# A change to a kernel

A Trainium2 kernel in raw Bass. Each change is traced through the code before it is run; then its result is given, and at the end why.

## The inputs

From the reference program:

~~~python
kernel_name = 'mk_xattn_seq_d2_seqx_r4_1b2e32'
~~~

The reference program's inputs, by name, type and shape:

~~~text
x: float32 [16, 128, 512]
ctx_2048: float32 [16, 128, 512]
mask_BxS2_ik0: int32 [16, 128]
mask_Bx1xSxS2_ff0: float32 [16, 1, 128, 128]
L0_xattn_q_w: float32 [512, 512]
L0_xattn_q_b: float32 [512]
L0_xattn_kv_w: float32 [512, 1024]
L0_xattn_kv_b: float32 [1024]
L0_xattn_out_w: float32 [512, 512]
L0_xattn_out_b: float32 [512]
L0_xattn_postnorm_w: float32 [512]
L0_xattn_mlp_w1: float32 [512, 2048]
L0_xattn_mlp_b1: float32 [2048]
L0_xattn_mlp_w2: float32 [2048, 512]
L0_xattn_mlp_b2: float32 [512]
L1_xattn_Wq: float32 [512, 512]
L1_xattn_bq: float32 [512]
L1_xattn_Wk: float32 [512, 128]
L1_xattn_bk: float32 [128]
L1_xattn_Wv: float32 [512, 128]
L1_xattn_bv: float32 [128]
L1_xattn_Wo: float32 [512, 512]
L1_xattn_bo: float32 [512]
L1_xattn_gamma: float32 [512]
L1_xattn_beta: float32 [512]
~~~

## The kernel

This version passes the check below. Parts that the changes do not touch are left out, as marked.

~~~python
from contextlib import ExitStack
import concourse.bass as bass
from concourse import mybir
F32 = mybir.dt.float32
F32R = mybir.dt.float32r
I32 = mybir.dt.int32
ALU = mybir.AluOpType
ACT = mybir.ActivationFunctionType
AX = mybir.AxisListType
B, R, H = 16, 128, 512
P = 128
KC = H // P
FF = 4 * H
FC = FF // P
EPS = 1e-6
HEADS0, DH0 = 16, 32
HEADS1, KV1, DH1 = 32, 8, 16
GROUPS1 = HEADS1 // KV1
NEWTON = 3
FAR = 3.4028234e38
NEG = -1e30
SB = 4
RC = 2
ROUNDS = KC // RC
HALVES = ("hi", "lo")
PASSES = ((0, 0), (0, 1), (1, 0))
class Walk:
    def __init__(self, per_step):
        self.per_step, self.n, self.it, self.steps = per_step, dict.fromkeys(per_step, 0), None, 0
    def enter(self, it, steps):
        self.it, self.steps, self.entered = it, steps, dict(self.n)
    def leave(self, iterations):
        for name, per in self.per_step.items():
# ... lines 34 to 36 left out
        self.it = None
    def so_far(self, name, slots=1, slot=0):
        before = (self.n[name] - slot + slots - 1) // slots
# ... lines 40 to 43 left out
    def use(self, name, slots=1):
        slot = self.n[name] % slots
        before = self.so_far(name, slots, slot)
# ... lines 47 to 52 left out
class Staging:
# ... lines 54 to 56 left out
        self.first = [sum(len(part) for part in parts[:n]) for n in range(len(parts) + 1)]
# ... lines 58 to 61 left out
        self.hi = top.enter_context(nc.semaphore("staged_hi"))
        self.split = top.enter_context(nc.semaphore("staged_split"))
# ... lines 64 to 72 left out
    def splits(self, u):
        return sum(unit[2] for unit in self.units[:u])
    def load(self, sp, u):
        before = self.sharing(u)[:-1]
        if before:
            sp.wait_ge(self.split, self.splits(before[-1] + 1))
        for parts, cols, frm in self.units[u][1]:
            to = self.view(u)[parts]
            sp.dma_start(to if cols is None else to[:, :, cols], frm).then_inc(self.loaded[self.slot(u)], 16)
    def prefetched(self, n):
        return range(self.first[n], min(self.first[n] + self.SLOTS, self.first[n + 1]))
    def take_hi(self, nc, act, u, targets):
        act.wait_ge(self.loaded[self.slot(u)], self.loads(u))
        for view, (hi, _) in targets:
            nc.scalar.activation(hi, view(self.view(u)), ACT.Copy).then_inc(self.hi, 1)
    def take_lo(self, nc, dve, u, targets):
        for n, (view, (hi, lo)) in enumerate(targets):
            dve.wait_ge(self.hi, self.splits(u) + n + 1)
            nc.vector.tensor_tensor(lo, view(self.view(u)), hi.bitcast(F32), ALU.subtract)\
                .then_inc(self.split, 1)
def whole(staged):
    return staged
def split_product(nc, out, stationary, moving, chunks, first=True, last=True):
    for k in range(chunks):
        for a, b in PASSES:
            mm = nc.tensor.matmul(out, stationary(a, k), moving(b, k),
                                  start=first and k == 0 and (a, b) == PASSES[0],
                                  stop=last and k == chunks - 1 and (a, b) == PASSES[-1])
    return mm
def xattn_kernel(nc, x, ctx_rows, key_mask, add_mask, q_w0, q_b0, kv_w0, kv_b0, out_w0, out_b0, post_w0,
                 w1, b1, w2, b2, Wq, bq, Wk, bk, Wv, bv, Wo, bo, gamma, beta, out):
    with ExitStack() as top:
        ident = top.enter_context(nc.sbuf_tensor("ident", [P, P], F32))
        kept_n = nc.dram_tensor("kept_n", [B, P, KC, R], F32, kind="Internal").ap()
        kept_y = nc.dram_tensor("kept_y", [B, R, H], F32, kind="Internal").ap()
        kept_c = nc.dram_tensor("kept_c", [B, 2, P, KC, R], F32, kind="Internal").ap()
        kept = (kept_n, kept_y, kept_c)
        n_in = top.enter_context(nc.sbuf_tensor("n_in", [P, KC, 2 * R], F32))
        y_rows = [top.enter_context(nc.sbuf_tensor(f"y_rows{i}", [P, H], F32)) for i in range(2)]
        sems = {name: [top.enter_context(nc.semaphore(f"{name}{i}")) for i in range(2)]
                for name in ("n_stored", "y_stored", "c_stored", "y_loaded")}
        sems["n_loaded"] = top.enter_context(nc.semaphore("n_loaded"))
        handed = (kept, n_in, y_rows, sems)
        S = [top.enter_context(nc.psum_tensor(f"S{j}", [P, 512], F32)) for j in range(SB)]
        J = [top.enter_context(nc.psum_tensor(f"J{j}", [P, 512], F32)) for j in range(2)]
        O = top.enter_context(nc.psum_tensor("O", [P, 512], F32))
        T = top.enter_context(nc.psum_tensor("T", [P, 512], F32))
        banks = (S, J, O, T)
        every = slice(0, P)
        half = [slice(2 * u, 2 * u + 2) for u in range(FC // 2)]
        part0 = [(H, [(every, None, by_chunk(q_w0)[:, half[u]])], 1) for u in range(2)]
        part0 += [(2 * H, [(every, None, by_chunk(kv_w0)[:, k:k + 1])], 2) for k in range(KC)]
        part0 += [(H, [(every, None, by_chunk(out_w0)[:, half[u]])], 1) for u in range(2)]
        part1 = []
        for u in range(FC // 2):
            part1 += [(2 * P, [(every, None, by_chunk(w1)[:, :, u * 2 * P:(u + 1) * 2 * P])], 1),
                      (H, [(every, None, by_chunk(w2)[:, half[u]])], 1)]
        KW1 = KV1 * DH1
        o_rows = Wo.rearrange("(g c d) n -> g d c n", c=GROUPS1, d=DH1)
        part2 = [(H, [(every, None, by_chunk(Wq)[:, half[u]])], 1) for u in range(2)]
        part2 += [(2 * KW1, [(every, slice(0, KW1), by_chunk(Wk)), (every, slice(KW1, 2 * KW1), by_chunk(Wv))], 1)]
        part2 += [(H, [(slice(DH1 * g, DH1 * (g + 1)), None, o_rows[g][:, half[u]]) for g in range(KV1)], 1)
                  for u in range(2)]
        staging = Staging(nc, top, [part0, part1, part2], 6)
# ... lines 137 to 144 stand in the diff
def engine_ops(**own):
    assert set(own) <= set(OPS)
    return dict.fromkeys(OPS, lambda *_: None) | own
def attention(nc, top, staging, L, ident, handed, banks, x, ctx_rows, mask, q_b, kv_b, o_b,
              norm_w, norm_b, out):
    S, J, O, T = banks
    (kept_n, kept_y, kept_c), n_in, y_rows, sems = handed
    st = ExitStack()
    def sb(name, shape, dt=F32):
        return st.enter_context(nc.sbuf_tensor(f"{name}_{L}", shape, dt))
    def sem(name):
        return top.enter_context(nc.semaphore(f"{name}_{L}"))
    keys = 2 * R if L == 0 else R
    per_bank = 512 // keys
    scale = 1.0 / DH0 if L == 0 else float(DH1) ** -0.5
    KW, KW1 = H, KV1 * DH1
    KINDS = (0, 1) if L == 0 else (1,)
    with st:
        wq = [sb(f"wq{h}", [P, KC, H], F32R) for h in HALVES]
        wo = [sb(f"wo{h}", [P, KC, H], F32R) for h in HALVES]
        if L == 0:
            wk = [sb(f"wk{h}", [P, KC, KW], F32R) for h in HALVES]
            wv = [sb(f"wv{h}", [P, KC, KW], F32R) for h in HALVES]
        else:
            wc = [sb(f"wc{h}", [P, KC, 2 * KW1], F32R) for h in HALVES]
        bq_all = sb("bq_all", [P, H])
        bo_all = sb("bo_all", [P, H])
        nw_all = sb("nw_all", [P, H])
# ... lines 173 to 178 left out
            nb_all = sb("nb_all", [P, H])
            bc_all = sb("bc_all", [P, 2 * KW1])
            parity = sb("parity", [P, 2])
            cT = [[sb(f"cT{i}{h}", [P, KC, R], F32R) for h in HALVES] for i in range(2)]
            natural_rows = [{1: y_rows[i][:, :]} for i in range(2)]
        resid = [sb(f"resid{i}", [P, H]) for i in range(2)]
        hT = [sb(f"hT{h}", [P, KC, len(KINDS), R], F32R) for h in HALVES]
        of_kind = {kind: n for n, kind in enumerate(KINDS)}
        Qn = sb("Qn", [P, H])
        QT = [[sb(f"QT{i}{h}", [P, KC, R], F32R) for h in HALVES] for i in range(2)]
# ... lines 189 to 195 left out
            Cn = sb("Cn", [P, KW1])
# ... lines 197 to 199 left out
        pr = [sb(f"pr{i}", [P, SB, 512]) for i in range(2)]
        nmax = [sb(f"nmax{i}", [P, SB * per_bank]) for i in range(2)]
        den = [sb(f"den{i}", [P, SB * per_bank]) for i in range(2)]
        rec = [sb(f"rec{i}", [P, SB * per_bank]) for i in range(2)]
        pT = sb("pT", [P, SB, 512])
        aT = [[sb(f"aT{i}{h}", [P, KC, R], F32R) for h in HALVES] for i in range(1 + L)]
        res = sb("res", [P, H])
        nrm = sb("nrm", [P, H])
        stat = sb("stat", [P, 16])
        if L == 1:
            three_halves = sb("three_halves", [P, 1])
            fin = [sb(f"fin{i}", [P, H]) for i in range(2)]
        consts_loaded, zeroed, prepared = map(sem, ("consts_loaded", "zeroed", "prepared"))
# ... lines 213 to 217 left out
            rows_loaded = sems["y_loaded"]
            c_loaded = [sem(f"c_loaded{i}") for i in range(2)]
            parity_ready, c_hi = sem("parity_ready"), sem("c_hi")
        mask_loaded = [sem(f"mask_loaded{i}") for i in range(2)]
        stored = [sem(f"stored{i}") for i in range(2)]
# ... lines 223 to 229 left out
            sem, ("resid_ready", "madd_ready", "hT_hi", "bank_seen", "p_ready", "rec_ready", "normed",
                  "aT_hi", "q_hi", "k_hi", "summed", "squared", "small", "guess_ready", "newton",
                  "root_ready", "nrm_ready", "scaled", "fin_ready"))
# ... lines 233 to 239 left out
        u0 = staging.first[2 * L]
        targets = {}
# ... lines 242 to 252 left out
        end = staging.first[2 * L + 1]
# ... lines 254 to 304 left out
            def exp(j):
                if behind:
                    do["exp"](b, s, 0, j)
# ... lines 308 to 435 left out
        with nc.Block() as block:
# ... lines 437 to 439 left out
                def load_rows(b, s):
                    if L == 0:
                        sp.dma_start(rows[s][:, 0, :], ctx_rows[b]).then_inc(rows_loaded[s], 16)
                        sp.dma_start(rows[s][:, 1, :], x[b]).then_inc(rows_loaded[s], 16)
                    else:
                        sp.dma_start(y_rows[s][:, :], kept_y[b]).then_inc(rows_loaded[s], 16)
                def load_mask(b, s):
                    if L == 0:
                        sp.dma_start(mrow[s][:, :], mask[b].partition_broadcast(P)).then_inc(mask_loaded[s], 16)
                    else:
                        sp.dma_start(madd[s][:, :], mask[b, 0]).then_inc(mask_loaded[s], 16)
                def load_context(b, s):
                    for h in range(2):
                        sp.dma_start(cT[s][h][:, :, :].bitcast(F32), kept_c[b, h]).then_inc(c_loaded[s], 16)
# ... lines 454 to 478 left out
                def turn(b, s, kind):
                    j, n = w.use("J", 2)
                    if kind == 0:
                        turned[:] = [(J_taken[j], n + 1)]
# ... lines 483 to 485 left out
                        sp.dma_start(kept_c[b, h], hT[h][:, :, 0, :].bitcast(F32)).then_inc(sems["c_stored"][s], 16)
# ... lines 487 to 489 left out
                def store(b, s):
                    sp.wait_ge(*finished[0])
                    sp.dma_start(kept_n[b], n_out[s][:, :, :]).then_inc(sems["n_stored"][s], 16)
# ... lines 493 to 515 left out
                        sp.wait_ge(sems["y_stored"][s], 16 * (B // 2))
                        sp.wait_ge(sems["c_stored"][s], 32 * (B // 2))
# ... lines 518 to 605 left out
                            act.wait_ge(sems["c_stored"][1 - s], m * 32)
# ... lines 607 to 609 left out
                def query(b, s):
                    w.use("J")
# ... lines 612 to 618 left out
                def context(b, s):
                    w.use("J")
                def value(b, s, kind):
                    w.use("J")
                def turn_query(b, s):
                    _, n = w.use("T")
                    act.wait_ge(T_full, n + 1)
                    nc.scalar.activation(QT[s][0][:, :, :], T[:, :].rearrange("p (k r) -> p k r", k=KC),
                                         ACT.Copy, scale=scale).then_inc(q_hi, 1)
# ... lines 628 to 636 left out
                def scores(b, s, r):
                    w.use("S")
# ... lines 639 to 650 left out
                def probs(b, s, r):
                    _, n = w.use("S")
                    for j in range(1, SB, 2):
                        act.wait_ge(S_full[j], n + 1)
                        nc.scalar.activation(pT[:, j, :], S[j][:, :], ACT.Copy).then_inc(S_taken[j], 1)
                def output(b, s):
                    j, n = w.use("J", 2)
                    if L == 0:
                        act.wait_ge(J_taken[j], n + 1)
                        nc.scalar.activation(nrm[:, :], res[:, :], ACT.Square, accum_out=stat[:, 0:1])\
                            .then_inc(squared, 1)
# ... lines 662 to 685 left out
                def turn(b, s, kind):
                    low[kind] = w.use("J", 2)
# ... lines 688 to 710 left out
                        def by_group(t):
                            return t[:, :].rearrange("p (g c d) -> p g c d", c=GROUPS1, d=DH1)
# ... lines 713 to 727 left out
                        def heads(t):
                            return t[:, KW1:2 * KW1].rearrange("p (m a d) -> p a m d", a=2, d=DH1)[:, a]
# ... lines 730 to 755 left out
                def scores(b, s, r):
                    _, scored[r] = w.use("S")
# ... lines 758 to 782 left out
                def probs(b, s, r):
                    _, n = w.use("S")
                    for j in range(0, SB, 2):
                        dve.wait_ge(S_full[j], n + 1)
                        nc.vector.tensor_copy(pT[:, j, :], S[j][:, :]).then_inc(S_taken[j], 1)
# ... lines 788 to 863 left out
            def _(pe):
# ... lines 865 to 915 left out
                def turn_context(b, s):
                    pe.wait_ge(*natural["context"])
                    j, n = w.use("J", 2)
                    natural["turned_context"] = (J_taken[j], n + 1)
                    pe.wait_ge(J_taken[j], n)
                    nc.tensor.transpose(J[j][:, 0:R], Cn[:, :], ident[:, :]).then_inc(J_full[j], 1)
# ... lines 922 to 924 left out
                def scores(b, s, r):
# ... lines 926 to 928 left out
                    for c in range(RC):
                        for qh, kh in PASSES:
                            for j in range(SB):
# ... lines 932 to 936 left out
                                if c == RC - 1 and (qh, kh) == PASSES[-1]:
                                    mm.then_inc(S_full[j], 1)
                turned = {}
                def probs(b, s, r):
# ... lines 941 to 943 left out
                    for j in range(SB):
# ... lines 945 to 950 left out
                        mm.then_inc(S_full[j], 1)
                def values(b, s, r):
                    _, n = w.use("O")
                    pe.wait_ge(O_taken, n)
                    for j in range(SB):
                        pe.wait_ge(S_taken[j], turned[r] + 1)
                    if L == 0:
                        for c in range(RC):
                            for kind in range(2):
                                for j in range(SB):
                                    head = 4 * (RC * r + c) + j
                                    at = (c * 2 + kind) * R
                                    mm = nc.tensor.matmul(O[32 * j:32 * (j + 1), c * R:(c + 1) * R],
                                                          V[s][:, kind, head * DH0:(head + 1) * DH0],
                                                          pT[:, j, at:at + R], start=kind == 0, stop=kind == 1)
                    else:
                        for a in range(2):
                            for j in range(SB):
                                mm = nc.tensor.matmul(O[32 * j:32 * (j + 1), 0:RC * R], V[s][:, j, a, :],
                                                      pT[:, j, a * RC * R:(a + 1) * RC * R],
                                                      start=a == 0, stop=a == 1)
                    mm.then_inc(O_full, 1)
                def output(b, s):
                    pe.wait_ge(O_taken, w.event("done") * ROUNDS)
                    j, n = w.use("J", 2)
                    pe.wait_ge(J_taken[j], n)
                    split_product(nc, J[j][:, :], lambda h, k: aT[s if L else 0][h][:, k, :], lambda h, k: wo[h][:, k, :], KC)\
                        .then_inc(J_full[j], 1)
                def finish(b, s):
                    if L == 0:
                        _, n = w.use("T")
                        pe.wait_ge(T_taken, n)
                        pe.wait_ge(nrm_ready, w.so_far("done"))
                        for k in range(KC):
                            mm = nc.tensor.transpose(T[:, k * R:(k + 1) * R], nrm[:, k * P:(k + 1) * P], ident[:, :])
                        mm.then_inc(T_full, 1)
                all_entries(pe, w, engine_ops(weights_ready=weights_ready, turn=turn, query=query, key=key, value=value,
# ... lines 988 to 993 stand in the diff
    LAG = 2
    RING = 4
    st = ExitStack()
    def sb(name, shape, dt=F32):
        return st.enter_context(nc.sbuf_tensor(f"{name}_m", shape, dt))
    def sem(name):
        return top.enter_context(nc.semaphore(f"{name}_m"))
    with st:
        up = [sb(f"up{h}", [P, KC, FF], F32R) for h in HALVES]
        down = [sb(f"down{h}", [P, FC, H], F32R) for h in HALVES]
        b1_part = sb("b1_part", [P, FC, 1])
        b2_all = sb("b2_all", [P, H])
        nT = [[sb(f"nT{i}{h}", [P, KC, PR], F32R) for h in HALVES] for i in range(2)]
        g = [sb(f"g{i}", [P, PR]) for i in range(RING)]
        gs = [[sb(f"g{i}{h}", [P, PR], F32R) for h in HALVES] for i in range(RING)]
        resid = [sb(f"resid{t}", [P, H]) for t in range(2)]
        y_out = [sb(f"y_out{r}", [P, H]) for r in range(2)]
        consts_loaded = sem("consts_loaded")
        J_full = [sem(f"J_full{i}") for i in range(2)]
        J_taken = [sem(f"J_taken{i}") for i in range(2)]
        A_full = [sem(f"A_full{i}") for i in range(4)]
        A_taken = [sem(f"A_taken{i}") for i in range(4)]
        resid_loaded = [sem(f"resid_loaded{t}") for t in range(2)]
        resid_ready = [sem(f"resid_ready{t}") for t in range(2)]
        n_hi, n_split, g_hi, g_split = map(sem, ("n_hi", "n_split", "g_hi", "g_split"))
        PER_PAIR = dict(J=FC, g=FC, pair=1, n=1)
        u0 = staging.first[1]
        targets = {}
# ... lines 1022 to 1034 left out
        with nc.Block() as block:
            @block.sync
            def _(sp):
                with nc.allow_non_contiguous_dma(reason="2048 bias values, one per partition and chunk"):
                    sp.dma_start(b1_part[:, :, :], b1.rearrange("(c p a) -> p c a", p=P, a=1))\
                        .then_inc(consts_loaded, 16)
                sp.dma_start(b2_all[:, :], b2.partition_broadcast(P)).then_inc(consts_loaded, 16)
                for r in range(2):
                    sp.dma_start(resid[r][:, :], x[r]).then_inc(resid_loaded[r], 16)
                def load_n(i):
                    sp.wait_ge(n_split, i)
                    for r in range(2):
                        sp.dma_start(n_in[:, :, r * R:(r + 1) * R], kept_n[i * 2 + r]).then_inc(sems["n_loaded"], 16)
                def store_y(i, t, taken):
                    for r in range(2):
                        sp.wait_ge(A_taken[2 * t + r], taken)
                        sp.dma_start(kept_y[i * 2 + r], y_out[r][:, :]).then_inc(sems["y_stored"][r], 16)
                def load_residual(i, t, taken):
                    store_y(i - 1, 1 - t, taken)
                    for r in range(2):
                        sp.dma_start(resid[r][:, :], x[i * 2 + r]).then_inc(resid_loaded[r], 16)
# ... lines 1056 to 1069 left out
                    sp.wait_ge(sems["y_stored"][s], 16)
                    sp.dma_start(y_rows[s][:, :], kept_y[s]).then_inc(sems["y_loaded"][s], 16)
# ... lines 1072 to 1075 left out
            def _(pool):
                pool.wait_ge(consts_loaded, 32)
                with pool.Fori(0, PAIRS) as i:
                    for t in range(2):
                        pool.wait_ge(resid_loaded[t], i * 16 + 16)
                        pool.tensor_tensor(resid[t][:, :], resid[t][:, :], b2_all[:, :], ALU.add)\
                            .then_inc(resid_ready[t], 1)
# ... lines 1083 to 1134 left out
                            dve.wait_ge(sems["y_stored"][r], i * 16)
# ... lines 1136 to 1189 left out
    for i, (shape, dtype) in enumerate(_OUTS):
# ... lines 1191 to 1195 left out
~~~

## The check

Each version is built for the chip and then run in the instruction-level simulator with its race detector on. The run must end, and the outputs must be finite and agree with the reference within bounds. A version can fail by a data race, a semaphore race, a deadlock, NaN or inf, wrong values, a read of memory that it has not written, or a refusal by the build. The simulator fills memory that was never written with NaN and refuses most reads of bytes that still belong to an earlier tile.

## Change 1, to the kernel above

~~~diff
--- before.py
+++ after.py
@@ -137,8 +137,7 @@
         attention(nc, top, staging, 0, ident, handed, banks, x, ctx_rows, key_mask, q_b0,
                   (kv_b0,), out_b0, post_w0, None, None)
         mlp(nc, top, staging, handed, S, J, x, b1, b2)
-        attention(nc, top, staging, 1, ident, handed, banks, x, ctx_rows, add_mask, bq,
-                  (bk, bv), bo, gamma, beta, out)
+        second_attention(nc, top, staging, ident, handed, banks, add_mask, bq, bk, bv, bo, gamma, beta, out)
 OPS = ("weights", "weights_ready", "turn", "turn_low", "query", "key", "value", "turn_query", "context",
        "turn_context", "scores", "mask", "exp", "normalise", "probs", "values", "output", "moments", "root",
        "norm", "affine", "residual", "projected", "finish", "load", "keep", "store")
@@ -988,6 +987,533 @@
                                               turn_query=turn_query, context=context, turn_context=turn_context,
                                               scores=scores, probs=probs, values=values, output=output,
                                               finish=finish, projected=projected))
+class Entry:
+    def __init__(self, n, it=None):
+        self.n, self.it, self.s = n, it, n % 2
+    def plus(self, d):
+        return Entry(self.n + d, self.it)
+    def exists(self):
+        return self.it is not None or 0 <= self.n < B
+    def count(self, per, more=0):
+        fixed = self.n * per + more
+        return fixed if self.it is None else self.it * (2 * per) + fixed
+    def uses(self, per):
+        fixed = (self.n // 2 + 1) * per
+        return fixed if self.it is None else self.it * per + fixed
+    def index(self):
+        return self.n if self.it is None else self.it * 2 + self.n
+def wait(eng, sem, value):
+    if not isinstance(value, int) or value > 0:
+        eng.wait_ge(sem, value)
+def all_periods(eng, period):
+    for n in (-1, 0, 1):
+        period(Entry(n))
+    with eng.Fori(0, (B - 4) // 2) as it:
+        period(Entry(2, it))
+        period(Entry(3, it))
+    for n in (B - 2, B - 1, B):
+        period(Entry(n))
+def second_attention(nc, top, staging, ident, handed, banks, mask, q_b, k_b, v_b, o_b, norm_w, norm_b, out):
+    S, G, O, T = banks
+    PT = (O, T)
+    (_, kept_y, kept_c), _, y_rows, sems = handed
+    STEPS, EIGHT = ROUNDS * SB, 2 * SB
+    scale = float(DH1) ** -0.5
+    KW1 = KV1 * DH1
+    st = ExitStack()
+    def sb(name, shape, dt=F32):
+        return st.enter_context(nc.sbuf_tensor(f"{name}_1", shape, dt))
+    def sem(name):
+        return top.enter_context(nc.semaphore(f"{name}_1"))
+    with st:
+        wq = [sb(f"wq{h}", [P, KC, H], F32R) for h in HALVES]
+        wo = [sb(f"wo{h}", [P, KC, H], F32R) for h in HALVES]
+        wc = [sb(f"wc{h}", [P, KC, 2 * KW1], F32R) for h in HALVES]
+        bq_all, bo_all, nw_all, nb_all = (sb(n, [P, H]) for n in ("bq_all", "bo_all", "nw_all", "nb_all"))
+        bc_all = sb("bc_all", [P, 2 * KW1])
+        parity = sb("parity", [P, 2])
+        three_halves = sb("three_halves", [P, 1])
+        cT = [[sb(f"cT{i}{h}", [P, KC, R], F32R) for h in HALVES] for i in range(2)]
+        madd = [sb(f"madd{i}", [P, R]) for i in range(2)]
+        resid = [sb(f"resid{i}", [P, H]) for i in range(2)]
+        hT = [sb(f"hT{h}", [P, KC, R], F32R) for h in HALVES]
+        Qn = sb("Qn", [P, H])
+        QT = [[sb(f"QT{i}{h}", [P, KC, R], F32R) for h in HALVES] for i in range(2)]
+        Cn = sb("Cn", [P, KW1])
+        KT = [[sb(f"KT{i}{h}", [P, 2, R], F32R) for h in HALVES] for i in range(2)]
+        V = [sb(f"V{i}", [P, SB, 2, 32]) for i in range(2)]
+        pr = [sb(f"pr{k}", [P, 2 * RC, R]) for k in range(STEPS)]
+        nmax = [sb(f"nmax{k}", [P, 2 * RC]) for k in range(STEPS)]
+        den = [sb(f"den{r}", [P, RC * EIGHT]) for r in range(ROUNDS)]
+        rec = [sb(f"rec{r}", [P, RC * EIGHT, DH1]) for r in range(ROUNDS)]
+        pT = [sb(f"pT{r}", [P, SB, RC, 2, R]) for r in range(ROUNDS)]
+        an = [sb(f"an{r}", [P, RC * R]) for r in range(ROUNDS)]
+        inv = [sb(f"inv{r}", [P, RC * R]) for r in range(ROUNDS)]
+        aT = [[sb(f"aT{i}{h}", [P, KC, R], F32R) for h in HALVES] for i in range(2)]
+        res, nrm = sb("res", [P, H]), sb("nrm", [P, H])
+        stat = sb("stat", [P, 16])
+        fin = [sb(f"fin{i}", [P, H]) for i in range(2)]
+        y_loaded = sems["y_loaded"]
+        consts_loaded, prepared, parity_ready = map(sem, ("consts_loaded", "prepared", "parity_ready"))
+        mask_loaded, c_loaded, stored = ([sem(f"{n}{i}") for i in range(2)] for n in ("mask_loaded", "c_loaded", "stored"))
+        turned, q_full, qt_full, c_full, ct_full, s_full, o_full, out_full = map(
+            sem, ("turned", "q_full", "qt_full", "c_full", "ct_full", "s_full", "o_full", "out_full"))
+        p_full, copied = ([sem(f"{n}{i}") for i in range(2)] for n in ("p_full", "copied"))
+        r_full, r_spread = map(sem, ("r_full", "r_spread"))
+        a_seen, moments_seen, scores_seen = map(sem, ("a_seen", "moments_seen", "scores_seen"))
+        h_hi, q_hi, k_hi, exped = map(sem, ("h_hi", "q_hi", "k_hi", "exped"))
+        h_ready, q_added, q_ready, c_ready, k_ready, masked, rec_ready, a_scaled, res_ready = map(
+            sem, ("h_ready", "q_added", "q_ready", "c_ready", "k_ready", "masked", "rec_ready", "a_scaled", "res_ready"))
+        summed, small, guess_ready, nrm_ready = map(sem, ("summed", "small", "guess_ready", "nrm_ready"))
+        a_hi, a_ready, resid_ready, newton, root_ready, scaled, fin_ready = map(
+            sem, ("a_hi", "a_ready", "resid_ready", "newton", "root_ready", "scaled", "fin_ready"))
+        SMALL = 3
+        u0, end = staging.first[2], staging.first[3]
+        QUERY, CONTEXT, OUT = (u0, u0 + 1), u0 + 2, (end - 2, end - 1)
+        targets = {CONTEXT: [(whole, [w_[:, :, :] for w_ in wc])]}
+        for n in range(2):
+            ks = slice(2 * n, 2 * n + 2)
+            targets[QUERY[n]] = [(whole, [w_[:, ks, :] for w_ in wq])]
+            targets[OUT[n]] = [(whole, [w_[:, ks, :] for w_ in wo])]
+        with nc.Block() as block:
+            @block.sync
+            def _(sp):
+                def load_context(e):
+                    for h in range(2):
+                        sp.dma_start(cT[e.s][h][:, :, :].bitcast(F32), kept_c[e.index(), h])\
+                            .then_inc(c_loaded[e.s], 16)
+                def load_mask(e):
+                    sp.dma_start(madd[e.s][:, :], mask[e.index(), 0]).then_inc(mask_loaded[e.s], 16)
+                def load_rows(e):
+                    sp.dma_start(y_rows[e.s][:, :], kept_y[e.index()]).then_inc(y_loaded[e.s], 16)
+                def store(e):
+                    sp.wait_ge(fin_ready, e.count(1, 1))
+                    sp.dma_start(out[e.index()], fin[e.s][:, :]).then_inc(stored[e.s], 16)
+                def period(b):
+                    if b.exists() and b.plus(2).exists():
+                        sp.wait_ge(resid_ready, b.count(1, 1))
+                        sp.wait_ge(turned, b.count(1, 1))
+                        load_rows(b.plus(2))
+                        sp.wait_ge(c_full, b.count(1, 1))
+                        load_context(b.plus(2))
+                    if b.plus(-2).exists():
+                        store(b.plus(-2))
+                    if b.exists() and b.plus(2).exists():
+                        sp.wait_ge(masked, b.count(STEPS, STEPS))
+                        load_mask(b.plus(2))
+                for s in range(2):
+                    sp.wait_ge(sems["y_stored"][s], 16 * (B // 2))
+                    sp.wait_ge(sems["c_stored"][s], 32 * (B // 2))
+                    sp.nop().then_inc(stored[s], 16)
+                load_context(Entry(0))
+                load_mask(Entry(0))
+                for to, frm in [(bq_all[:, :], q_b), (bc_all[:, 0:KW1], k_b), (bc_all[:, KW1:2 * KW1], v_b),
+                                (bo_all[:, :], o_b), (nw_all[:, :], norm_w), (nb_all[:, :], norm_b)]:
+                    sp.dma_start(to, frm.partition_broadcast(P)).then_inc(consts_loaded, 16)
+                load_context(Entry(1))
+                load_mask(Entry(1))
+                for u in range(u0, end):
+                    if u not in staging.prefetched(2):
+                        staging.load(sp, u)
+                all_periods(sp, period)
+                store(Entry(B - 1))
+                for s in range(2):
+                    sp.wait_ge(stored[s], 16 * (B // 2 + 1))
+            @block.gpsimd
+            def _(pool):
+                for s in range(2):
+                    pool.memset(V[s][:, :, :, :], 0.0).then_inc(prepared, 1)
+                pool.memset(three_halves[:, :], 1.5).then_inc(prepared, 1)
+                pool.wait_ge(prepared, 3)
+                pool.wait_ge(consts_loaded, 96)
+                pool.nop().then_inc(scaled, 1)
+                def residual(e):
+                    wait(pool, res_ready, e.count(1, -1))
+                    pool.wait_ge(y_loaded[e.s], e.uses(16))
+                    pool.tensor_tensor(resid[e.s][:, :], y_rows[e.s][:, :], bo_all[:, :], ALU.add)\
+                        .then_inc(resid_ready, 1)
+                def attended(e, r):
+                    if r == 0:
+                        wait(pool, out_full, e.count(1, -1))
+                    hi, lo = (t[:, RC * r:RC * (r + 1), :].rearrange("p c r -> p (c r)") for t in aT[e.s])
+                    pool.wait_ge(a_scaled, e.count(ROUNDS, r + 1))
+                    pool.nop().then_inc(a_seen, 1)
+                    pool.tensor_copy(hi, an[r][:, :]).then_inc(a_hi, 1)
+                    pool.wait_ge(a_hi, e.count(ROUNDS, r + 1))
+                    pool.tensor_tensor(lo, an[r][:, :], hi.bitcast(F32), ALU.subtract).then_inc(a_ready, 1)
+                def root(e):
+                    y, t, h = (stat[:, c:c + 1] for c in (2, 3, 10))
+                    pool.wait_ge(guess_ready, e.count(1, 1))
+                    step = 0
+                    for _ in range(NEWTON):
+                        for to, in0, in1, op in ((t, y, y, ALU.mult), (t, t, h, ALU.mult),
+                                                 (t, t, three_halves[:, :], ALU.add), (y, y, t, ALU.mult)):
+                            step += 1
+                            pool.tensor_tensor(to, in0, in1, op).then_inc(newton, 1)
+                            pool.wait_ge(newton, e.count(4 * NEWTON, step))
+                    pool.nop().then_inc(root_ready, 1)
+                def affine(e):
+                    pool.wait_ge(nrm_ready, e.count(1, 1))
+                    pool.wait_ge(stored[e.s], e.uses(16))
+                    pool.tensor_tensor(fin[e.s][:, :], nrm[:, :], nw_all[:, :], ALU.mult).then_inc(scaled, 1)
+                    pool.wait_ge(scaled, e.count(1, 2))
+                    pool.tensor_tensor(fin[e.s][:, :], fin[e.s][:, :], nb_all[:, :], ALU.add).then_inc(fin_ready, 1)
+                def period(b):
+                    if b.plus(-2).exists():
+                        root(b.plus(-2))
+                    if b.plus(-1).exists():
+                        attended(b.plus(-1), 1)
+                    if b.plus(-2).exists():
+                        affine(b.plus(-2))
+                    if b.plus(1).exists():
+                        residual(b.plus(1))
+                    if b.exists():
+                        attended(b, 0)
+                all_periods(pool, period)
+                root(Entry(B - 1))
+                affine(Entry(B - 1))
+            @block.scalar
+            def _(act):
+                def turn(e):
+                    act.wait_ge(turned, e.count(1, 1))
+                    nc.scalar.activation(hT[0][:, :, :], G[1][:, :].rearrange("p (k r) -> p k r", k=KC), ACT.Copy)\
+                        .then_inc(h_hi, 1)
+                def turn_query(e):
+                    act.wait_ge(qt_full, e.count(1, 1))
+                    nc.scalar.activation(QT[e.s][0][:, :, :], G[0][:, :].rearrange("p (k r) -> p k r", k=KC),
+                                         ACT.Copy, scale=scale).then_inc(q_hi, 1)
+                def turn_context(e):
+                    act.wait_ge(ct_full, e.count(1, 1))
+                    for a in range(2):
+                        last = nc.scalar.activation(KT[e.s][0][:, a, :], G[0][:, 0:R], ACT.Copy,
+                                                    scale=parity[:, a:a + 1])
+                    last.then_inc(k_hi, 1)
+                def exp(e, k):
+                    r, j = k // SB, k % SB
+                    act.wait_ge(masked, e.count(STEPS, k + 1))
+                    if j == 0:
+                        wait(act, rec_ready, e.count(ROUNDS, r - 1))
+                    for i in range(2 * RC):
+                        at = (i // 2) * EIGHT + 2 * j + i % 2
+                        last = nc.scalar.activation(pr[k][:, i, :], pr[k][:, i, :], ACT.Exp, bias=nmax[k][:, i:i + 1],
+                                                    scale=-1.0, accum_out=den[r][:, at:at + 1])
+                    last.then_inc(exped, 1)
+                def copy(e, k):
+                    r, j = k // SB, k % SB
+                    act.wait_ge(p_full[1], e.count(SB, k // 2 + 1))
+                    wait(act, o_full, e.count(ROUNDS, r - 1))
+                    nc.scalar.activation(pT[r][:, j, :, :, :].rearrange("p c a k -> p (c a k)"), PT[1][:, :], ACT.Copy)\
+                        .then_inc(copied[1], 1)
+                def spread(e, r):
+                    act.wait_ge(r_full, e.count(ROUNDS, r + 1))
+                    wait(act, a_scaled, e.count(ROUNDS, r - 1))
+                    nc.scalar.activation(inv[r][:, :], G[r][:, 0:RC * R], ACT.Copy).then_inc(r_spread, 1)
+                def period(b):
+                    before, after = b.plus(-1), b.plus(1)
+                    if b.exists():
+                        exp(b, 0)
+                    if before.exists():
+                        copy(before, 7)
+                    if b.exists():
+                        exp(b, 1)
+                    if before.exists():
+                        spread(before, 1)
+                    if b.exists():
+                        exp(b, 2)
+                        copy(b, 1)
+                        exp(b, 3)
+                    if after.exists():
+                        turn_query(after)
+                    if b.exists():
+                        exp(b, 4)
+                        copy(b, 3)
+                        exp(b, 5)
+                    if after.exists():
+                        turn_context(after)
+                    if b.it is None and b.n == -1:
+                        for u in OUT:
+                            staging.take_hi(nc, act, u, targets[u])
+                    if b.exists():
+                        spread(b, 0)
+                        exp(b, 6)
+                        copy(b, 5)
+                    if b.plus(2).exists():
+                        turn(b.plus(2))
+                    if b.exists():
+                        exp(b, 7)
+                turn(Entry(0))
+                for u in QUERY + (CONTEXT,):
+                    staging.take_hi(nc, act, u, targets[u])
+                act.wait_ge(parity_ready, 2)
+                all_periods(act, period)
+            @block.vector
+            def _(dve):
+                halves = ident[:, :].rearrange("p (m a d) -> p a m d", a=2, d=DH1)
+                for a in range(2):
+                    nc.vector.tensor_reduce(parity[:, a:a + 1], halves[:, a], AX.XY, ALU.add).then_inc(parity_ready, 1)
+                def turn(e):
+                    dve.wait_ge(h_hi, e.count(1, 1))
+                    nc.vector.tensor_tensor(hT[1][:, :, :], G[1][:, :].rearrange("p (k r) -> p k r", k=KC),
+                                            hT[0][:, :, :].bitcast(F32), ALU.subtract).then_inc(h_ready, 1)
+                def query(e):
+                    def by_group(t):
+                        return t[:, :].rearrange("p (g c d) -> p g c d", c=GROUPS1, d=DH1)
+                    dve.wait_ge(q_full, e.count(1, 1))
+                    nc.vector.tensor_tensor(Qn[:, :].rearrange("p (c g d) -> p g c d", c=GROUPS1, d=DH1),
+                                            by_group(G[0]), by_group(bq_all), ALU.add).then_inc(q_added, 1)
+                def turn_query(e):
+                    dve.wait_ge(q_hi, e.count(1, 1))
+                    nc.vector.scalar_tensor_tensor(QT[e.s][1][:, :, :], G[0][:, :].rearrange("p (k r) -> p k r", k=KC),
+                                                   scale, QT[e.s][0][:, :, :].bitcast(F32), ALU.mult, ALU.subtract)\
+                        .then_inc(q_ready, 1)
+                def context(e):
+                    def heads(t, a):
+                        return t[:, KW1:2 * KW1].rearrange("p (m a d) -> p a m d", a=2, d=DH1)[:, a]
+                    dve.wait_ge(c_full, e.count(1, 1))
+                    nc.vector.tensor_tensor(Cn[:, :], G[1][:, 0:KW1], bc_all[:, 0:KW1], ALU.add)
+                    for a in range(2):
+                        last = nc.vector.tensor_tensor(V[e.s][:, :, a, a * DH1:(a + 1) * DH1],
+                                                       heads(G[1], a), heads(bc_all, a), ALU.add)
+                    last.then_inc(c_ready, 1)
+                def turn_context(e):
+                    dve.wait_ge(k_hi, e.count(1, 1))
+                    for a in range(2):
+                        last = nc.vector.scalar_tensor_tensor(
+                            KT[e.s][1][:, a, :], G[0][:, 0:R], parity[:, a:a + 1],
+                            KT[e.s][0][:, a, :].bitcast(F32), ALU.mult, ALU.subtract)
+                    last.then_inc(k_ready, 1)
+                def mask_max(e, k):
+                    j = k % SB
+                    if k == 0:
+                        dve.wait_ge(mask_loaded[e.s], e.uses(16))
+                    if j == 0:
+                        dve.wait_ge(s_full, e.count(ROUNDS, k // SB + 1))
+                    wait(dve, p_full[k % 2], e.count(SB, k // 2 - SB + 1))
+                    dve.nop().then_inc(scores_seen, 1)
+                    for i in range(2 * RC):
+                        last = nc.vector.tensor_tensor_reduce(
+                            pr[k][:, i, :], S[j][:, i * R:(i + 1) * R], madd[e.s][:, :], -1.0, FAR, ALU.add, ALU.min,
+                            nmax[k][:, i:i + 1])
+                    last.then_inc(masked, 1)
+                def invert(e, r):
+                    dve.wait_ge(exped, e.count(STEPS, SB * r + SB))
+                    nc.vector.reciprocal(rec[r][:, :, :], den[r][:, :].unsqueeze(2).broadcast_to([P, RC * EIGHT, DH1]))\
+                        .then_inc(rec_ready, 1)
+                def copy(e, k):
+                    r, j = k // SB, k % SB
+                    dve.wait_ge(p_full[0], e.count(SB, k // 2 + 1))
+                    nc.vector.tensor_copy(pT[r][:, j, :, :, :].rearrange("p c a k -> p (c a k)"), PT[0][:, :])\
+                        .then_inc(copied[0], 1)
+                def attended(e, r):
+                    dve.wait_ge(o_full, e.count(ROUNDS, r + 1))
+                    wait(dve, a_ready, e.count(ROUNDS, r - 1))
+                    dve.wait_ge(r_spread, e.count(ROUNDS, r + 1))
+                    nc.vector.tensor_tensor(an[r][:, :], G[r][:, 0:RC * R], inv[r][:, :], ALU.mult)\
+                        .then_inc(a_scaled, 1)
+                def output(e):
+                    dve.wait_ge(out_full, e.count(1, 1))
+                    wait(dve, nrm_ready, e.count(1))
+                    dve.wait_ge(resid_ready, e.count(1, 1))
+                    nc.vector.tensor_tensor(res[:, :], G[1][:, :], resid[e.s][:, :], ALU.add).then_inc(res_ready, 1)
+                def moments(e):
+                    m, y, t, h = (stat[:, c:c + 1] for c in (1, 2, 3, 10))
+                    dve.wait_ge(res_ready, e.count(1, 1))
+                    nc.vector.bn_stats(stat[:, 4:10], res[:, :]).then_inc(summed, 1)
+                    dve.wait_ge(summed, e.count(1, 1))
+                    dve.nop().then_inc(moments_seen, 1)
+                    nc.vector.bn_aggr(stat[:, 0:2], stat[:, 4:10]).then_inc(small, 1)
+                    dve.wait_ge(small, e.count(SMALL, 1))
+                    nc.vector.tensor_scalar(stat[:, 11:12], m, EPS, None, ALU.add).then_inc(small, 1)
+                    dve.wait_ge(small, e.count(SMALL, 2))
+                    nc.vector.tensor_scalar(h, stat[:, 11:12], -0.5, None, ALU.mult)
+                    nc.vector.tensor_scalar(t.bitcast(I32), stat[:, 11:12].bitcast(I32), 1, None,
+                                            ALU.logical_shift_right).then_inc(small, 1)
+                    dve.wait_ge(small, e.count(SMALL, 3))
+                    nc.vector.tensor_scalar(y.bitcast(I32), t.bitcast(I32), -1.0, float(0x5F3759DF), ALU.mult,
+                                            ALU.add).then_inc(guess_ready, 1)
+                def norm(e):
+                    dve.wait_ge(root_ready, e.count(1, 1))
+                    dve.wait_ge(scaled, e.count(1, 1))
+                    nc.vector.tensor_scalar(nrm[:, :], res[:, :], stat[:, 0:1], stat[:, 2:3],
+                                            ALU.subtract, ALU.mult).then_inc(nrm_ready, 1)
+                def period(b):
+                    before, after = b.plus(-1), b.plus(1)
+                    if b.exists():
+                        mask_max(b, 2)
+                    if before.exists():
+                        copy(before, 6)
+                        invert(before, 1)
+                    if b.exists():
+                        mask_max(b, 3)
+                        copy(b, 0)
+                    if after.exists():
+                        query(after)
+                    if b.exists():
+                        mask_max(b, 4)
+                    if before.exists():
+                        attended(before, 1)
+                    if b.exists():
+                        mask_max(b, 5)
+                        copy(b, 2)
+                    if after.exists():
+                        turn_query(after)
+                        context(after)
+                    if b.plus(-2).exists():
+                        norm(b.plus(-2))
+                    if b.exists():
+                        mask_max(b, 6)
+                        invert(b, 0)
+                        copy(b, 4)
+                        mask_max(b, 7)
+                    if after.exists():
+                        turn_context(after)
+                    if b.it is None and b.n == -1:
+                        for u in OUT:
+                            staging.take_lo(nc, dve, u, targets[u])
+                    if before.exists():
+                        output(before)
+                    if after.exists():
+                        mask_max(after, 0)
+                    if b.plus(2).exists():
+                        turn(b.plus(2))
+                    if before.exists():
+                        moments(before)
+                    if b.exists():
+                        attended(b, 0)
+                    if after.exists():
+                        mask_max(after, 1)
+                turn(Entry(0))
+                for u in QUERY + (CONTEXT,):
+                    staging.take_lo(nc, dve, u, targets[u])
+                dve.wait_ge(consts_loaded, 96)
+                dve.wait_ge(prepared, 3)
+                all_periods(dve, period)
+                norm(Entry(B - 1))
+            @block.tensor
+            def _(pe):
+                def turn(e):
+                    pe.wait_ge(y_loaded[e.s], e.uses(16))
+                    wait(pe, res_ready, e.count(1, -2))
+                    for k in range(KC):
+                        mm = nc.tensor.transpose(G[1][:, k * R:(k + 1) * R], y_rows[e.s][:, k * P:(k + 1) * P],
+                                                 ident[:, :])
+                    mm.then_inc(turned, 1)
+                def query(e):
+                    if e.it is None and e.n == 0:
+                        pe.wait_ge(staging.split, staging.splits(QUERY[1] + 1))
+                    pe.wait_ge(h_ready, e.count(1, 1))
+                    wait(pe, a_scaled, e.count(ROUNDS, -3))
+                    split_product(nc, G[0][:, :], lambda h, k: hT[h][:, k, :], lambda h, k: wq[h][:, k, :], KC)\
+                        .then_inc(q_full, 1)
+                def turn_query(e):
+                    pe.wait_ge(q_added, e.count(1, 1))
+                    for c in range(KC):
+                        mm = nc.tensor.transpose(G[0][:, c * R:(c + 1) * R], Qn[:, c * P:(c + 1) * P], ident[:, :])
+                    mm.then_inc(qt_full, 1)
+                def context(e):
+                    if e.it is None and e.n == 0:
+                        pe.wait_ge(staging.split, staging.splits(CONTEXT + 1))
+                    pe.wait_ge(c_loaded[e.s], e.uses(32))
+                    wait(pe, a_scaled, e.count(ROUNDS, -2))
+                    split_product(nc, G[1][:, 0:2 * KW1], lambda h, k: cT[e.s][h][:, k, :],
+                                  lambda h, k: wc[h][:, k, :], KC).then_inc(c_full, 1)
+                def turn_context(e):
+                    pe.wait_ge(c_ready, e.count(1, 1))
+                    pe.wait_ge(q_ready, e.count(1, 1))
+                    nc.tensor.transpose(G[0][:, 0:R], Cn[:, :], ident[:, :]).then_inc(ct_full, 1)
+                def scores(e, r):
+                    if r == 0:
+                        pe.wait_ge(k_ready, e.count(1, 1))
+                    wait(pe, masked, e.count(STEPS, SB * r))
+                    for c in range(RC):
+                        for qh, kh in PASSES:
+                            for j in range(SB):
+                                strip = slice(32 * j, 32 * (j + 1))
+                                mm = nc.tensor.matmul(S[j][:, c * 256:(c + 1) * 256],
+                                                      QT[e.s][qh][strip, RC * r + c, :], KT[e.s][kh][strip, :, :],
+                                                      start=(qh, kh) == PASSES[0], stop=(qh, kh) == PASSES[-1])
+                    mm.then_inc(s_full, 1)
+                def probs(e, k):
+                    t = k % 2
+                    pe.wait_ge(exped, e.count(STEPS, k + 1))
+                    wait(pe, copied[t], e.count(SB, k // 2))
+                    for i in range(2 * RC):
+                        mm = nc.tensor.transpose(PT[t][:, i * R:(i + 1) * R], pr[k][:, i, :], ident[:, :])
+                    mm.then_inc(p_full[t], 1)
+                def inverse(e, r):
+                    if r == 0:
+                        wait(pe, a_scaled, e.count(ROUNDS, -1))
+                    else:
+                        wait(pe, res_ready, e.count(1))
+                    pe.wait_ge(rec_ready, e.count(ROUNDS, r + 1))
+                    for c in range(RC):
+                        mm = nc.tensor.transpose(G[r][:, c * R:(c + 1) * R], rec[r][:, c * EIGHT:(c + 1) * EIGHT, :],
+                                                 ident[:, :])
+                    mm.then_inc(r_full, 1)
+                def values(e, r):
+                    pe.wait_ge(r_spread, e.count(ROUNDS, r + 1))
+                    for t in range(2):
+                        pe.wait_ge(copied[t], e.count(SB, 2 * r + 2))
+                    for a in range(2):
+                        for j in range(SB):
+                            mm = nc.tensor.matmul(G[r][32 * j:32 * (j + 1), 0:RC * R], V[e.s][:, j, a, :],
+                                                  pT[r][:, j, :, a, :], start=a == 0, stop=a == 1)
+                    mm.then_inc(o_full, 1)
+                def output(e, half):
+                    if e.it is None and e.n == 0:
+                        pe.wait_ge(staging.split, staging.splits(end))
+                    if half == 0:
+                        pe.wait_ge(a_scaled, e.count(ROUNDS, 2))
+                        wait(pe, c_ready, min(e.n + 3, B) if e.it is None else e.count(1, 3))
+                    pe.wait_ge(a_ready, e.count(ROUNDS, half + 1))
+                    for k in (2 * half, 2 * half + 1):
+                        for a, b in PASSES:
+                            mm = nc.tensor.matmul(G[1][:, :], aT[e.s][a][:, k, :], wo[b][:, k, :],
+                                                  start=k == 0 and (a, b) == PASSES[0],
+                                                  stop=k == KC - 1 and (a, b) == PASSES[-1])
+                    if half == 1:
+                        mm.then_inc(out_full, 1)
+                def period(b):
+                    before, after = b.plus(-1), b.plus(1)
+                    if before.exists():
+                        probs(before, 7)
+                    if after.exists():
+                        query(after)
+                    if b.exists():
+                        probs(b, 0)
+                    if before.exists():
+                        inverse(before, 1)
+                    if b.exists():
+                        scores(b, 1)
+                        probs(b, 1)
+                    if before.exists():
+                        values(before, 1)
+                    if b.exists():
+                        probs(b, 2)
+                    if after.exists():
+                        turn_query(after)
+                        context(after)
+                    if b.exists():
+                        probs(b, 3)
+                    if before.exists():
+                        output(before, 0)
+                    if after.exists():
+                        turn_context(after)
+                    if b.exists():
+                        probs(b, 4)
+                    if before.exists():
+                        output(before, 1)
+                    if after.exists():
+                        scores(after, 0)
+                    if b.exists():
+                        inverse(b, 0)
+                        probs(b, 5)
+                        values(b, 0)
+                        probs(b, 6)
+                    if b.plus(2).exists():
+                        turn(b.plus(2))
+                turn(Entry(0))
+                all_periods(pe, period)
 def mlp(nc, top, staging, handed, S, J, x, b1, b2):
     (kept_n, kept_y, _), n_in, y_rows, sems = handed
     PAIRS, PR = B // 2, 2 * R
~~~

### Trace

1. Hunks.
- Hunk 1: the call `attention(..., 1, ...)` becomes `second_attention(...)`. It takes the same staging part 2, and `handed`, `banks`, `add_mask`.
- Hunk 2a: `Entry`, `wait`, `all_periods` give periods -1, 0, 1, six loop trips of two, then 14, 15, 16.
- Hunk 2b: `second_attention` allocates new SBUF, about 50 semaphores, S0..S3, G=(J0,J1), PT=(O,T).
- Hunk 2c: new SP, Pool, ACT, DVE and PE streams.

2. Counting. In the loop `Entry(2, it)` and `Entry(3, it)` cover b=2..13. `count` gives `it*2*per + n*per + more`, so b=8 (it=3, n=2) gives 8*per. `uses` gives `(n//2+1)*per + it*per`, which is 5*per for b=8, its fifth use of slot 0. `plus(-2)` of n=2 is 0, and parity is kept. `exists()` is always true in the loop, where b+2 reaches at most 15 and b-2 at least 0. This closes.

3. Space. Large items in KiB: wq, wo 32; wc 8; four constants 8; cT, QT and aT 24; hT 4; KT 4; V 2; pr 16; pT 16; rec, an, inv 6; resid, res/nrm, fin 12; Qn and smaller items about 5. That is near 137, plus about 25 for staging, n_in, y_rows and ident. It is far below 208 KiB. The banks are the existing eight.

4. G[1] lifetime. The PE order in period b is `inverse(before,1)`, `values(before,1)`, `context(after)`, `output(before)`, `turn(b+2)`. Does each writer wait for the last reader?
- `inverse(before,1)` follows `query(after)`, which waits `h_ready` after+1, so `turn(after)` was consumed.
- `values` waits `r_spread`.
- `context(e)` waits `a_scaled` 2e-2. DVE increments in the order (b-1,1), (b,0), so (e-2,1) is number 2e-2. Exact.
- `output(e,0)` waits `c_ready` e+3, that is context(e+2); the tail caps it at 16.
- `turn(e)` waits `res_ready` e-2, which is output(e-3). Exact.

With no output (period 0, `turn(2)`), `turn_context(1)` has already waited `c_ready` 2. In period -1, `turn_context(0)` covers `turn(1)`. Closed.

5. G[0]. `query(e)` waits `a_scaled` 2e-3 = (e-2,0), the previous content. `turn_query` waits `q_added`, `turn_context` waits `q_ready`, and `inverse(b,0)` comes after `scores(after,0)`, which waits `k_ready`. At b=15 no scores follow, and `inverse(15,0)` waits `a_scaled` 29 = (14,0). The ACT and DVE reads of G are chained by `h_hi`, `q_hi` and `k_hi`; the read in `attended` follows `o_full`, which follows `r_spread`. No bank conflict, which the Trainium skill's PSUM page would report even for reads against reads.

6. S and PT. `scores(e,r)` waits `masked` 8e+4r, so all four banks are read. `probs(e,k)` waits `copied[t]` 4e+k//2, the copy of k-2. Closed.

7. pr, nmax, den, rec.
- `mask_max(e,k)` waits `p_full[k%2]` 4e+k//2-3, exactly probs(e-1,k), which itself waited `exped`; so nmax is free as well.
- `exp` at j=0 waits `rec_ready` 2e+r-1, the invert of (e-1,r).
- `invert` has no wait for PE's read of rec. DVE's earlier `attended(e-1,r)` waited `o_full`, and values follow inverse on PE. Closed.

8. pT. ACT copies wait `o_full` 2e+r-1. Do the DVE copies lack a guard? `copy(b,4)` (r=1) follows `attended(before,1)`, and `copy(b,0)` follows `attended(b-1,0)` at the previous period's end; both waited `o_full`. `copy(before,6)` is covered by the preceding period.

9. an, inv, aT. `attended` waits `a_ready` 2e+r-1. `spread` waits `a_scaled` 2e+r-1. Pool waits `out_full` e-1, so output(e-2), the last user of the aT slot, is done. Pool waits `a_hi` between copy and subtract, as the Trainium skill's GPSIMD page asks where other cores could lag. All Pool operands are SBUF.

10. QT, KT, Cn, V, hT. `turn_query(e)` and `turn_context(e)` reuse slots last read by scores(e-2,1), earlier on PE. DVE's Cn write follows its own `turn_context(e-1)`, which waited `k_hi` after `ct_full`. V is zeroed by Pool, awaited with `prepared` 3, and only half `a*DH1` is rewritten; values(e-2,1) is covered by `attended(before,1)`. ACT rewrites hT after `turned`, and PE issues that transpose after the query that read hT. DVE uses parity without its own wait, but `k_hi` comes from ACT, which waited `parity_ready` 2.

11. Layout. S[j] columns are c*256+a*128+key, so i=2c+a. den column c*8+2j+a, repeated 16 times and transposed, lands on partition 32j+16a+d, column c*128+query. `values` puts head a of strip j at the same partition, since V is nonzero only at a*16. The a=0 matmul starts each quadrant and a=1 adds. aT chunk 2r+c agrees with Wo's `(g c d)` staging. pr holds -(s+m) and nmax its minimum, so exp of -pr+nmax is right. Newton is y(1.5 - 0.5vy²).

12. Tail statistics. `norm(e)` waits `scaled` e+1: the nop plus e multiplies, so nrm is free. `affine` waits e+2. `output` waits `nrm_ready` e before overwriting res. `moments` rewrites stat only after `norm(e-1)`, which waited `root_ready`. Dependent stat steps on DVE have `small` waits. `newton` counts 12e+step.

13. SP. y_rows 0 and 1 come from the mlp's tail, giving `y_loaded` 16 each; row b+2 is loaded after `resid_ready` and `turned` b+1. cT waits `c_full`, madd waits `masked` 8b+8. `consts_loaded` reaches 96. `stored`: one nop of 16 and eight stores give 144 = 16*9; `affine(14)` needs 128, the nop and stores 0..12. Two loads sharing `c_loaded` are awaited at their full 32. Part 2 has five units: `prefetched(2)` covers the first four, and this block's SP stream loads the fifth with `staging.load`; splits run QUERY, CONTEXT, OUT in unit order.

14. Deadlock at middle b. `scores(b,1)` needs `mask_max(b,3)`, behind `invert(before,1)`, which needs ACT's previous exp 7. `output(before,0)` needs `context(after)` on DVE, behind `copy(b,2)` (probs(b,2), earlier on PE) and `turn_query` (ACT after exp 3). `scores(after,0)` needs `mask_max(b,7)`, behind `norm(b-2)` (Pool's first task) and `copy(b,4)` (probs(b,4), earlier). ACT `spread(b,0)` needs inverse(b,0), with `invert(b,0)` before `mask_max(b,7)`. `turn(b+2)` needs `output(before)`, behind `resid_ready` b from Pool's period b-2. Its rows need only residual(b). Period 16 and the epilogue finish root, affine, norm and store for 15. No cycle.

15. Operand forms. The rec slice passed to `transpose` is three-dimensional, contiguous, 128 elements. Pool writes an F32R tile with `tensor_copy`. DVE instructions take one PSUM tensor at most, and bn_stats takes 512 elements. Whether the builder objects to the 3-D stationary or the Pool rounding copy cannot be settled from the printed lines; nothing there forbids either.

16. Weighing: no failure follows. The riskiest access is G[1], shared by five producers, closed by `wait(pe, c_ready, ...)` and `wait(pe, res_ready, e.count(1, -2))`. The forecast is a pass; what remains is a refusal of an operand form or a detector rule about unincremented intermediate instructions.

Verdict before the run: it passes the check (chance of passing: 75 in 100).

### Result

The version passed the check. It also gave the right result on a Trainium2 chip.

## Why change 1 passed

A near version failed with a data race:

~~~text
PsumBankConflict: PSUM bank conflict (core 0): PE WRITE(J0) and the earlier Activation READ(J0) both use PSUM bank 4, partitions 0-31, and nothing orders them: the earlier instruction is Activation instruction #795 and engine PE is only synchronized with Activation instructions through #788.
Prior Instruction I-6210 : ACT Activation out=[dt.float32r@KT1hi_1_set+128:[[256, 128], [1, 128]]] in=[dt.float32@J0_set:[[512, 128], [1, 128]], 0, dt.float32@parity_1_set+1:[[2, 128], [1, 1]], 0] func=ActivationFunctionType.Copy  update:S[k_hi_1]++1
[cut]
~~~

From that version to this one:

~~~diff
--- before.py
+++ after.py
@@ -1313,4 +1313,5 @@
                 def output(e):
                     dve.wait_ge(out_full, e.count(1, 1))
+                    wait(dve, nrm_ready, e.count(1))
                     dve.wait_ge(resid_ready, e.count(1, 1))
                     nc.vector.tensor_tensor(res[:, :], G[1][:, :], resid[e.s][:, :], ALU.add).then_inc(res_ready, 1)
@@ -1503,9 +1504,8 @@
                     if before.exists():
                         output(before, 1)
-                    if b.exists():
-                        inverse(b, 0)
                     if after.exists():
                         scores(after, 0)
                     if b.exists():
+                        inverse(b, 0)
                         probs(b, 5)
                         values(b, 0)
~~~

The place that the message names is J0, bank 4, which `G[0]` shares among query, the query transpose, the key transpose, `inverse(b,0)` and `values(b,0)`. `turn_context(after)` on PE fills `G[0][:, 0:R]`; ACT reads it into `KT[e.s][0]` with `.then_inc(k_hi, 1)`; DVE waits `k_hi`, reads the same bank and increments `k_ready`. PE learns that both reads are over only from `pe.wait_ge(k_ready, e.count(1, 1))`, which stands inside `scores(after, 0)`. Here `inverse(b, 0)` is issued after that call, so its transposes into `G[0]` follow both readers.

The near version issued `inverse(b, 0)` before `scores(after, 0)`. Its own waits, `a_scaled` and `rec_ready`, do not imply the new `k_hi`. The message names exactly this: PE WRITE(J0) against ACT READ(J0), whose output is `KT1hi_1` with update `k_hi_1`, and nothing ordering them. Moving the call down one place supplies the missing wait.

The deciding rule is in the message: accesses by two engines to one PSUM bank and the same partitions must be ordered. The Trainium skill's PSUM page says the same by bank and quadrant and reports a hardware error. What the near version does on a chip is not run; this version gave the right result there.

The trace in hindsight. The forecast was right. Step 5 decided it: "`inverse(b,0)` comes after `scores(after,0)`, which waits `k_ready`" is the order that the near version lacked. It also covered b=15, where no scores follow and `a_scaled` 29 is (14,0): 2*15-1 = 29.

Two are too short. In step 4, `inverse(before,1)` follows no `query(after)` at b=15 and b=16; there `wait(pe, res_ready, e.count(1))` inside `inverse` closes it. In step 14, the rows of `turn(b+2)` need more than `residual(b)`: their load also waits `turned` b+1, which `turn(b)` gives in PE's period b-2, so no cycle arises. Step 13's prefetch claim leans on left-out parts of `Staging` and of the earlier blocks; the split order is printed in `splits` and in the `take_lo` calls. The result settles step 15's doubts about the three-dimensional transpose operand and the Pool write to an F32R tile: the build accepted both.

Step 12 closes the res rewrite by the line `wait(dve, nrm_ready, e.count(1))`, which the near version also lacked; its message does not concern that line.

To carry over. When a kernel reuses one PSUM bank for several products, check that each new writer is issued after a wait on PE that implies every earlier reader on the other engines, and recheck it when a call moves, because the wait may live in a neighbouring call.
